# A change to a kernel

A Trainium2 kernel in raw Bass. Each change is traced through the code before it is run; then its result is given, and at the end why.

## The inputs

From the reference program:

~~~python
kernel_name = 'mk_gnn_resnorm_d2_gnn_r8_bd3a6d'
~~~

The reference program's inputs, by name, type and shape:

~~~text
x: float32 [12500, 32]
src: int32 [400000]
dst: int32 [400000]
edge_attr_2: float32 [400000, 2]
edge_attr_3: float32 [400000, 3]
edge_weight: float32 [400000]
L0_gnn_weight: float32 [9, 32, 32]
L0_gnn_root_w: float32 [32, 32]
L0_gnn_root_b: float32 [32]
L1_gnn_w1: float32 [1, 64]
L1_gnn_b1: float32 [64]
L1_gnn_w2: float32 [64, 384]
L1_gnn_b2: float32 [384]
~~~

## The kernel

This version passes the check below. Parts that the changes do not touch are left out, as marked.

~~~python
from contextlib import ExitStack
import concourse.bass as bass
from concourse import mybir
ALU = mybir.AluOpType
ACT = mybir.ActivationFunctionType
F32 = mybir.dt.float32
I32 = mybir.dt.int32
AX_X = mybir.AxisListType.X
P = 128
N = 12500
E = 400000
C = 32
T = E // P
G = 5
U = 5
B = T // (G * U)
TPP = 25
PL = T // TPP
WINDOW = 64
NP, NJ = 125, 100
TW = 6
HID = 64
R = 384
MUL = 8
ROW = 96
EPS = 1e-5
SLOTS = 3
CREDIT = U
SLOT = [u % SLOTS for u in range(U)]
AGO = [u - max(w for w in range(u - U, u) if SLOT[w % U] == SLOT[u]) for u in range(U)]
def back(g, u, k):
    return (g, u - k) if u >= k else (g - 1, u - k + U)
def place(g, u):
    return (g, u) if u < U else (g + 1, u - U)
def done(g, u):
# ... lines 36 to 41 stand in the diff
def build_program(nc, x, src, dst, edge_attr_2, edge_attr_3, edge_weight, weight0, root_w, root_b,
                  w1, b1, w2, b2, out):
    spans_dram = nc.dram_tensor("spans_dram", (PL, TW), F32).ap()
    table_dram = nc.dram_tensor("table_dram", (N, ROW), F32).ap()
    with ExitStack() as whole:
        def sbuf(name, shape, dtype=F32, scope=whole):
            return scope.enter_context(nc.sbuf_tensor(name, shape, dtype))
        keep = {
            "acc": sbuf("acc", [P, 12800]),
            "rel_t": sbuf("rel_t", [P, T]),
            "rho_t": sbuf("rho_t", [P, T, 3]),
            "nodes": sbuf("nodes", [P, NJ * C]),
# ... lines 54 to 67 left out
def unit_edges(array, i, u0, n):
    part = array[bass.ds(i * (U * EDGES) + u0 * EDGES, n * EDGES)]
    return part.rearrange("(u p j) -> p u j", u=n, j=G)
def unit_vectors(array, i, n):
    part = array[bass.ds(i * (U * EDGES), U * EDGES)]
    return part.rearrange("(u p j) c -> p u (j c)", u=U, j=G)
def load_passes(eng, keep):
    return eng.value_load(keep["span_i"][0:1, 0:1], min_val=0, max_val=N - 1) // WINDOW + 1
def start_passes(dve, keep, step, steps):
    dve.tensor_scalar(keep["window"][:, :], keep["iota"][:, :], -float(WINDOW), None, ALU.add)
    dve.tensor_scalar(keep["base_now"][:, :], keep["base_f"][0:1, :], -float(WINDOW), None, ALU.add).then_inc(step, 1)
    dve.wait_ge(step, steps + 1)
    return steps + 1
def next_pass(dve, keep, step, before):
    dve.tensor_scalar(keep["window"][:, :], keep["window"][:, :], float(WINDOW), None, ALU.add)
    dve.tensor_scalar(keep["base_now"][:, :], keep["base_now"][:, :], float(WINDOW), None, ALU.add).then_inc(step, 1)
# ... lines 84 to 87 left out
def load_offsets(nc, keep, first, n=U):
    row = keep["base_i"][0:1, bass.ds(first, n)]
    _, values = nc.values_load_multi_w_load_instructions(row, engines=(mybir.EngineType.DVE,), min_val=0, max_val=N,
                                                         skip_runtime_bounds_check_because="first destinations are node numbers, and clamped to N")
    return values
def load_indices(sp, src, idx, idx_landed, half, i):
    u0, n = ((0, 3), (3, 2))[half]
    sp.dma_start(idx[half][:, :, :], unit_edges(src, i, u0, n)).then_inc(idx_landed[half], 16)
def gather_unit(pool, table, idx, rows, width, u, gathers_begun, rows_landed):
    pool.sem_inc(gathers_begun, 1)
# ... lines 98 to 107 left out
def variance(dve, square, var, link):
    link(dve.tensor_reduce(var, square, AX_X, ALU.add))
    return dve.tensor_scalar(var, var, 1.0 / C, EPS, ALU.mult, ALU.add)
def scale(dve, part, var, approx, half, link):
    link(dve.reciprocal(approx, approx))
    link(dve.tensor_tensor(half, approx, var, ALU.mult))
    link(dve.scalar_tensor_tensor(out=half, in0=half, scalar=-0.5, in1=approx, op0=ALU.mult, op1=ALU.mult))
    link(dve.scalar_tensor_tensor(out=var, in0=half, scalar=1.5, in1=approx, op0=ALU.add, op1=ALU.mult))
    return dve.tensor_tensor(part, part, var.unsqueeze(2).to_broadcast(list(part.shape)), ALU.mult)
def spline_layer(nc, keep, x, src, dst, edge_attr_2, edge_attr_3, weight0, root_w, root_b, spans_dram, table_dram):
    acc, rel_t, rho_t, nodes, ident, base_f, idx = (keep[k] for k in ("acc", "rel_t", "rho_t", "nodes", "ident", "base_f", "idx"))
    K = 9 * C
# ... lines 120 to 125 stand in the diff
            return ctx.enter_context(nc.sbuf_tensor(name, shape, dtype))
        def psum(name, shape):
            return ctx.enter_context(nc.psum_tensor(name, shape, F32))
        def ring(name, shape, dtype=F32, n=SLOTS):
            return [sbuf(f"{name}{k}", shape, dtype) for k in range(n)]
# ... lines 131 to 148 stand in the diff
        bias, ones = sbuf("bias", [1, 4, C]), sbuf("ones", [1, NP])
        mid_r, mid_b, mid_w = sbuf("mid_r", [P, 4]), sbuf("mid_b", [1, 1]), sbuf("mid_w", [CH, 3])
        turned = ring("turned", [P, Q * C], n=2)
        turned_x = [turned[n][:, 0:4 * NP] for n in range(2)]
        count = ring("count", [NP, 2, Q // 2], n=2)
# ... lines 154 to 168 stand in the diff
        rw_turned, rw_ready, x_turned, x_copied = sem("rw_turned"), sem("rw_ready"), sem("x_turned"), sem("x_copied")
        root_ready, root_used = sem("root_ready"), sem("root_used")
        wk_landed, wk_ready = sem("wk_landed"), sem("wk_ready")
        idx_landed = [sem("l0_idx_a_landed"), sem("l0_idx_b_landed")]
        gathers_begun, window_ready, stream_landed, drained = sem("l0_gathers_begun"), sem("l0_window_ready"), sem("stream_landed"), sem("drained")
        rows_landed = [sem(f"l0_rows_landed{n}") for n in range(U)]
        basis_ready, spread_ready, hot_ready, near_ready = sem("basis_ready"), sem("spread_ready"), sem("l0_hot_ready"), sem("near_ready")
        summed, sums_ready, msg_ready, added = sem("summed"), sem("sums_ready"), sem("l0_msg_ready"), sem("l0_added")
        flat_ready, folded, folds_begun = sem("flat_ready"), sem("folded"), sem("folds_begun")
# ... lines 178 to 184 left out
        def _(sp):
# ... lines 186 to 189 left out
            for lo, hi in ROWSPLIT:
                sp.dma_start(dst_i[lo:hi, :], by_batch[lo:hi, :]).then_inc(dst_landed, 16)
# ... lines 192 to 195 left out
            for lo, hi in ROWSPLIT:
                sp.dma_start(nodes[lo:hi, :], by_node[lo:hi, :]).then_inc(nodes_landed, 16)
            for c in range(3):
                sp.dma_start(wk[0:CH, c, 0:C], weight0[3 * c:3 * c + 3].rearrange("k i o -> (k i) o")).then_inc(wk_landed, 16)
            def load_streams(i):
                sp.dma_start(dst_s[:, :, :], unit_edges(dst, i, 0, U)).then_inc(stream_landed, 16)
                sp.dma_start(pos_s[:, :, :], unit_vectors(edge_attr_2, i, 2)).then_inc(stream_landed, 16)
                sp.dma_start(vec_s[:, :, :], unit_vectors(edge_attr_3, i, 3)).then_inc(stream_landed, 16)
            load_streams(0)
# ... lines 205 to 210 left out
            with sp.Fori(0, passes) as p:
                def body(i, after):
                    g = p * B + i
                    for h, (u0, u1) in enumerate(((0, 3), (3, U))):
# ... lines 215 to 220 stand in the diff
            for h in range(2):
                sp.wait_ge(idx_landed[h], passes * (B * 16) + 16)
            sp.wait_ge(stream_landed, passes * (B * 48) + 48)
            sp.sem_inc(drained, 1)
            by_node = table_dram.rearrange("(p j) w -> p (j w)", p=NP)
            for n, (q0, q) in enumerate(PARTS):
                cols = slice(q0 * ROW, (q0 + q) * ROW)
                sp.wait_ge(table_ready, n + 1)
                for lo, hi in ROWSPLIT:
                    sp.dma_start(by_node[lo:hi, cols], table[lo:hi, cols]).then_inc(table_stored, 16)
            sp.wait_ge(table_stored, 32 * CHUNKS)
        @block.gpsimd
        def _(pool):
            pool.memset(ident[:, :], 0.0).then_inc(ident_made, 1)
# ... lines 235 to 245 left out
            with pool.Fori(0, passes * B - 1) as g:
                for u in range(U):
                    pool.wait_ge(spread_ready, done(g, u))
# ... lines 249 to 252 left out
        def _(dve):
            steps = [0]
            def link(ins):
                steps[0] += 1
                ins.then_inc(step, 1)
                dve.wait_ge(step, steps[0])
            dve.memset(rws[:, :], 0.0)
            link(dve.memset(wk[:, :, :], 0.0))
# ... lines 261 to 268 stand in the diff
            blocks = rw[:, :].rearrange("p (q c) -> p q c", c=C)
            link(dve.tensor_tensor(rw[:, :], x_ps[0][:, 0:P], ident[:, :], ALU.add))
            link(dve.tensor_reduce(mid_r[:, :], blocks, AX_X, ALU.add))
            link(dve.tensor_scalar(mid_r[:, :], mid_r[:, :], 1.0 / C, None, ALU.mult))
            dve.tensor_tensor(blocks, blocks, mid_r[:, :].unsqueeze(2).to_broadcast([P, 4, C]), ALU.subtract).then_inc(rw_ready, 1)
            dve.wait_ge(bias_landed, 16)
            link(dve.tensor_reduce(mid_b[:, :], bias[:, 0, :], AX_X, ALU.add))
            link(dve.tensor_scalar(mid_b[:, :], mid_b[:, :], 1.0 / C, None, ALU.mult))
            dve.tensor_tensor(bias[:, :, :], bias[:, :, :], mid_b[:, :].unsqueeze(2).to_broadcast([1, 4, C]), ALU.subtract).then_inc(rw_ready, 1)
            dve.wait_ge(dst_landed, 32)
            by_unit = dst_i.rearrange("p (u e) -> p u e", e=EDGES)
            dve.tensor_reduce(spans[:, 0:U], by_unit, AX_X, ALU.min)
            link(dve.tensor_reduce(span5[:, :], by_unit, AX_X, ALU.max))
# ... lines 282 to 288 stand in the diff
            dve.tensor_tensor(wk[0:CH, :, 0:C], wk[0:CH, :, 0:C], mid_w[:, :].unsqueeze(2).to_broadcast([CH, 3, C]), ALU.subtract).then_inc(wk_ready, 1)
            dve.wait_ge(base_landed, 16)
            first = base_f[:, :].rearrange("e (b w) -> e b w", w=TW)
            link(dve.tensor_reduce(widest[:, :], first[0:1, :, U], AX_X, ALU.max))
# ... lines 293 to 296 left out
            def prepare(g, i):
                def chain(ins, k):
                    ins.then_inc(prep, 1)
                    dve.wait_ge(prep, g * STEPS + k)
                tiles = bass.ds(i * UG, UG)
                rel = rel_t[:, tiles].rearrange("e (u j) -> e u j", j=G)
                pos = pos_s[:, :, :].rearrange("e u (j c) -> e (u j) c", c=2)
                vec = vec_s[:, :, :].rearrange("e u (j c) -> e (u j) c", c=3)
                f = factors[:, :, :].rearrange("e t (c k) -> e t c k", k=3)
                dve.wait_ge(stream_landed, g * 48 + 48)
                dve.tensor_copy(rel, dst_s[:, :, :])
# ... lines 308 to 313 stand in the diff
                chain(dve.tensor_scalar(f[:, :, :, 2], pos, 0.0, None, ALU.max), 3)
                chain(dve.tensor_tensor(f[:, :, :, 1], f[:, :, :, 0], f[:, :, :, 2], ALU.add), 4)
                chain(dve.tensor_scalar(f[:, :, :, 1], f[:, :, :, 1], -1.0, 1.0, ALU.mult, ALU.add), 5)
            def directions(g, i):
# ... lines 318 to 324 stand in the diff
                chain(dve.tensor_tensor(fix[:, :], near[:, :], near[:, :], ALU.mult), 7)
                chain(dve.tensor_tensor(fix[:, :], fix[:, :], length[:, :], ALU.mult), 8)
                chain(dve.tensor_scalar(fix[:, :], fix[:, :], -0.5, 1.5, ALU.mult, ALU.add), 9)
                chain(dve.tensor_tensor(fix[:, :], near[:, :], fix[:, :], ALU.mult), 10)
# ... lines 329 to 337 stand in the diff
                dve.tensor_tensor(hot[s][:, :, :], window_ps.unsqueeze(1).to_broadcast([P, G, WINDOW]),
                                  rel_t[:, bass.ds(i * UG + u * G, G)].unsqueeze(2).to_broadcast([P, G, WINDOW]), ALU.is_equal
                                  ).then_inc(hot_ready, 1)
                dve.wait_ge(basis_ready, done(g, u))
                dve.wait_ge(rows_landed[u], g * (16 * G) + 16 * G)
                dve.tensor_tensor(spread[s][:, :, 0:K].rearrange("e t (k c) -> e t k c", c=C),
                                  basis[s].unsqueeze(3).to_broadcast([P, G, 9, C]),
                                  rows[u][:, :, :].unsqueeze(2).to_broadcast([P, G, 9, C]), ALU.mult).then_inc(spread_ready, 1)
            def add(g, u, offset):
                dve.wait_ge(msg_ready, g + 2)
                dve.wait_ge(added, g * U + (u + CREDIT))
                at = acc[0:C + 1, bass.ds(offset, WINDOW)]
                dve.tensor_tensor(at, at, msg_ps[0:C + 1, u * WINDOW:(u + 1) * WINDOW], ALU.add).then_inc(added, 1)
            dve.sem_inc(summed, CREDIT)
            dve.sem_inc(msg_ready, 1)
            dve.sem_inc(added, CREDIT)
            LAG = 2
            with dve.Fori(0, passes) as p:
                next_pass(dve, keep, step, p * 2 + steps[0])
                dve.tensor_copy(window_ps, keep["window"][:, :]).then_inc(window_ready, 1)
                dve.wait_ge(window_ready, p + 1)
# ... lines 359 to 389 stand in the diff
                ins.then_inc(normal_step, 1)
                dve.wait_ge(normal_step, linked[0])
            for n in range(CHUNKS + 2):
                if n < CHUNKS:
                    b, q = n % 2, PARTS[n][1]
                    agg = agg_ps[b][0:NP, 0:2, 0:(q // 2) * (C + 1)].rearrange("p h (q c) -> p h q c", c=C + 1)
# ... lines 396 to 399 left out
                    dve.tensor_tensor(own.rearrange("p (h q) c -> p h q c", h=2), agg[:, :, :, 0:C],
                                      some.unsqueeze(3).to_broadcast([NP, 2, q // 2, C]), ALU.mult).then_inc(agg_used, 1)
                    dve.wait_ge(agg_used, n + 1)
                    dve.tensor_tensor(part_of(nodes, n), part_of(nodes, n), own, ALU.add).then_inc(centred, 1)
# ... lines 404 to 414 left out
        def _(pe):
            pe.wait_ge(ident_made, 2)
            pe.wait_ge(rw_landed, 64)
            pe.transpose(x_ps[0][:, 0:P], rws[:, :], ident[:, :]).then_inc(rw_turned, 1)
            pe.wait_ge(nodes_landed, 32)
            pe.wait_ge(rw_ready, 3)
            for m in range(len(GROUPS) + 1):
                if m < len(GROUPS):
# ... lines 423 to 425 left out
                    for k in range(steps):
                        last = pe.transpose(x_ps[m % 2][:, k * NP:(k + 1) * NP], nodes[0:NP, (j0 + 4 * k) * C:(j0 + 4 * k + 4) * C], ident[0:NP, 0:NP])
                    last.then_inc(x_turned, 1)
                if m >= 1:
# ... lines 430 to 433 left out
                    pe.matmul(root_ps[n % 2][0:NP, 0:steps * P].rearrange("p (k w) -> p k w", w=P), ones[:, :],
                              bias[:, :, :].rearrange("o q c -> o (q c)").unsqueeze(1).to_broadcast([1, steps, P]), start=True, stop=False,
                              skip_group_check=True)
                    for k in range(steps):
                        last = pe.matmul(root_ps[n % 2][0:NP, k * P:(k + 1) * P], turned_x[n % 2][:, k * NP:(k + 1) * NP], rw[:, :],
                                         start=False, stop=True, skip_group_check=True)
                    last.then_inc(root_ready, 1)
            pe.wait_ge(wk_ready, 2)
            pe.sem_inc(folded, CREDIT)
# ... lines 443 to 461 stand in the diff
                pe.wait_ge(added, g * U + CREDIT)
                for c in range(3):
                    m = CH + (c == 2)
# ... lines 465 to 482 stand in the diff
                    body(i, False, False)
                body(B - 1, False, True)
            pe.wait_ge(added, passes * (B * U) + CREDIT)
            pe.sem_inc(adds_done, 1)
            for n, (q0, qn) in enumerate(PARTS):
                if n >= 2:
                    pe.wait_ge(agg_used, n - 1)
                for q in range(qn):
                    h, at = q // (qn // 2), (q % (qn // 2)) * (C + 1)
                    j = q0 + q
                    last = pe.transpose(agg_ps[n % 2][0:NP, h, at:at + C + 1], acc[0:C + 1, j:j + NJ * (NP - 1) + 1:NJ],
                                        ident[0:C + 1, 0:C + 1])
                last.then_inc(agg_turned, 1)
        @block.scalar
        def _(act):
            act.wait_ge(ident_made, 2)
            act.activation(acc[0:C + 1, HALF:], ident[0:C + 1, 64:65].to_broadcast([C + 1, 12800 - HALF]), ACT.Copy).then_inc(acc_zeroed, 1)
            for m in range(len(GROUPS) + 1):
                if m < len(GROUPS):
                    w = GROUPS[m][1] * NP
# ... lines 503 to 505 left out
                    act.activation(turned_x[m % 2][:, 0:w], x_ps[m % 2][:, 0:w], ACT.Copy).then_inc(x_copied, 1)
                if m >= 1:
                    j0, steps = GROUPS[m - 1]
                    act.wait_ge(root_ready, m)
                    act.activation(nodes[0:NP, j0 * C:j0 * C + steps * P], root_ps[(m - 1) % 2][0:NP, 0:steps * P], ACT.Copy).then_inc(root_used, 1)
            act.sem_inc(flat_ready, CREDIT)
# ... lines 512 to 551 stand in the diff
                    act.activation(sq[n % 2][:, 0:PARTS[n][1], :], part_of(nodes, n), ACT.Square).then_inc(squared, 1)
                if 1 <= n <= CHUNKS:
                    b, q = (n - 1) % 2, PARTS[n - 1][1]
                    act.wait_ge(var_ready, n)
                    act.activation(rootv[b][:, 0:q], var[b][:, 0:q], ACT.Sqrt).then_inc(root_taken, 1)
                if n >= 2:
                    q0, q = PARTS[n - 2]
                    here = table[:, q0 * ROW:(q0 + q) * ROW].rearrange("p (q k w) -> p q k w", k=6, w=16)
                    part = part_of(nodes, n - 2)
                    act.wait_ge(normal, n - 1)
                    act.activation(here[:, :, 0, 0:MUL], part[:, :, 0:MUL], ACT.Copy)
                    by_place = part[:, :, MUL:].rearrange("p q (v o) -> p q o v", o=3)
                    act.activation(here[:, :, 1:4, 0:MUL], by_place, ACT.Copy)
                    act.activation(here[:, :, 4:6, 0:MUL], by_place[:, :, 0:2, :], ACT.Copy).then_inc(table_ready, 1)
            act.wait_ge(agg_turned, CHUNKS)
            act.activation(acc[0:48, 0:HALF], ident[0:48, 64:65].to_broadcast([48, HALF]), ACT.Copy)
def tensor_edges(nc, keep, src, table_dram, edge_weight, w1, b1, w2, b2):
    acc, rel_t, rho_t, ident, idx = keep["acc"], keep["rel_t"], keep["rho_t"], keep["ident"], keep["idx"]
# ... lines 570 to 572 left out
    OUTS = 16 + 3 * MUL
    I17 = 17
    HALF = 16 * I17
    X, Y = 3, G - 3
    with ExitStack() as ctx:
        def sbuf(name, shape, dtype=F32):
            return ctx.enter_context(nc.sbuf_tensor(name, shape, dtype))
        def ring(name, shape, dtype=F32):
            return [sbuf(f"{name}{n}", shape, dtype) for n in range(SLOTS)]
        def psum(name, shape):
            return ctx.enter_context(nc.psum_tensor(name, shape, F32))
# ... lines 584 to 587 left out
        DIST = ((0, 3), (3, U))
        dist = [dist_ab[HID * h:HID * (h + 1), (u - DIST[h][0]) * G * P:(u - DIST[h][0] + 1) * G * P] for u, h in enumerate((0, 0, 0, 1, 1))]
        hidden = ring("hidden", [P, G * P])
        hot = ring("hot1", [P, G, WINDOW])
# ... lines 592 to 601 left out
        sums_ps = [psum(f"sums1_ps{n}", [P, 512]) for n in range(SLOTS)]
        TURN = 320
# ... lines 604 to 614 left out
        along_ready, full_ready, summed, red_ready = sem("along_ready"), sem("full_ready"), sem("l1_summed"), sem("red_ready")
        turned, added = sem("l1_turned"), sem("l1_added")
        block = ctx.enter_context(nc.Block())
        def load_dist(eng, i, h):
            u0, u1 = DIST[h]
# ... lines 620 to 624 left out
        def _(sp):
            for h in range(2):
                sp.sem_inc(idx_landed[h], 16)
# ... lines 628 to 635 left out
            with sp.Fori(0, passes) as p:
                def body(i, after):
                    g = p * B + i
                    for h, (u0, u1) in enumerate(DIST):
                        for u in range(u0, u1):
                            sp.wait_ge(rows_landed[u], (g + 1) * (16 * G))
                        load_indices(sp, src, idx, idx_landed, h, after)
# ... lines 643 to 647 left out
            sp.sem_inc(indices_done, 1)
        @block.gpsimd
        def _(pool):
            pool.sem_inc(prods_ready[1], CREDIT)
            passes = load_passes(pool, keep)
            with pool.Fori(0, passes) as p:
                with pool.Fori(0, B) as i:
                    g = p * B + i
                    for u in range(U):
                        pool.wait_ge(prods_ready[1], g * U + (u - U + 1 + CREDIT))
# ... lines 658 to 661 left out
        def _(act):
            act.activation(acc[0:48, 6400:], ident[0:48, 64:65].to_broadcast([48, 6400]), ACT.Copy).then_inc(acc_clear, 1)
            act.wait_ge(w_landed, 96)
            act.sem_inc(hidden_ready, CREDIT)
            passes = load_passes(act, keep)
            with act.Fori(0, passes) as p:
                act.wait_ge(window_ready, p + 2)
                def body(i, after):
                    g = p * B + i
                    for u in range(U):
                        s = SLOT[u]
                        tiles = bass.ds(i * (U * G) + u * G, G)
                        act.wait_ge(full_ready, freed(g, u))
                        act.activation(rho5[s][:, :, 0:3], rho_t[:, tiles, :], ACT.Copy)
                        act.activation(rho5[s][:, :, 3:5], rho_t[:, tiles, 0:2], ACT.Copy).then_inc(rho_ready, 1)
                        h = 0 if u < DIST[0][1] else 1
                        act.wait_ge(dist_landed[h], (g + 1) * 16)
                        act.wait_ge(radial_ready[1], freed(g, u))
                        act.activation(hidden[s][0:HID, :].rearrange("h (j p) -> h j p", p=P), dist[u].rearrange("h (p j) -> h j p", j=G), ACT.Relu, bias=b1c[HID * h:HID * (h + 1), 0:1],
                                       scale=w1c[HID * h:HID * (h + 1), 0:1]
                                       ).then_inc(hidden_ready, 1)
                        act.wait_ge(summed, freed(g, u))
                        for j in range(G):
                            last = act.activation(hot[s][:, j, :], keep["window"][:, :], ACT.Abs,
                                                  bias=rel_t[:, bass.ds(i * (U * G) + (u * G + j), 1)], scale=-1.0)
                        last.then_inc(apart_ready, 1)
                        act.wait_ge(apart_ready, done(g, u))
                        act.activation(hot[s][:, :, :], hot[s][:, :, :], ACT.Relu, bias=one[:, 0:1], scale=-1.0).then_inc(hot_ready, 1)
                        if u + 1 in (DIST[0][1], DIST[1][1]):
                            act.wait_ge(hidden_ready, done(g, u) + CREDIT)
                            load_dist(act, after, h)
# ... lines 693 to 697 left out
            act.sem_inc(dists_done, 1)
        @block.tensor
        def _(pe):
            pe.wait_ge(w_ready, 1)
            for h in range(2):
                pe.sem_inc(radial_ready[h], CREDIT)
            passes = load_passes(pe, keep)
            def radials(g, u):
                s = SLOT[u]
                pe.wait_ge(hidden_ready, done(g, u) + CREDIT)
                for h, (j0, tiles) in enumerate(((0, X), (X, Y))):
                    pe.wait_ge(prods_ready[h], g * U + (u + CREDIT))
# ... lines 710 to 712 left out
            def sum_edges(g, u):
                s = SLOT[u]
                pe.wait_ge(full_ready, done(g, u) + CREDIT)
                pe.wait_ge(hot_ready, done(g, u))
                pe.wait_ge(added, freed(g, u))
                for j in range(G):
                    for k in range(2):
                        last = pe.matmul(sums_ps[s][k * WINDOW:(k + 1) * WINDOW, 0:HALF], hot[s][:, j, :],
                                         prods[s][:, j, MUL + 16 * k:MUL + 16 * (k + 1), :].rearrange("e o i -> e (o i)"),
                                         start=(j == 0), stop=(j == G - 1))
                last.then_inc(summed, 1)
            def turn(g, u):
                s = SLOT[u]
                pe.wait_ge(red_ready, done(g, u))
                for k in range(2):
                    last = pe.matmul(sums_ps[s][k * 32:(k + 1) * 32, TURN:TURN + WINDOW], red[s][:, :], ident[:, k * WINDOW:(k + 1) * WINDOW],
                                     start=True, stop=True)
                last.then_inc(turned, 1)
            with pe.Fori(0, passes) as p:
                radials(p * B, 0)
                def body(i, first, last):
                    g = p * B + i
                    for u in range(U):
                        if u + 1 < U:
                            radials(g, u + 1)
                        elif not last:
                            radials(g + 1, 0)
                        sum_edges(g, u)
                        if u >= 1 or not first:
                            turn(*back(g, u, 1))
                    if last:
                        turn(g, U - 1)
# ... lines 745 to 749 left out
        def _(dve):
# ... lines 751 to 754 left out
            dve.wait_ge(w_zero, SLOTS + 1)
# ... lines 756 to 760 left out
            K = HID + 1
# ... lines 762 to 771 left out
            dve.wait_ge(w_zero, SLOTS + 2)
            dve.scalar_tensor_tensor(out=pb[:, :, 0:MUL], in0=r11[:, :, :, 0], scalar=k0, in1=pb[:, :, 0:MUL], op0=ALU.mult,
                                     op1=ALU.add).then_inc(w_ready, 1)
            dve.sem_inc(added, CREDIT)
            dve.sem_inc(prods_ready[0], CREDIT)
            dve.sem_inc(full_ready, CREDIT)
            dve.sem_inc(summed, CREDIT)
# ... lines 779 to 781 left out
            def inputs_a(g, i, u):
# ... lines 783 to 785 left out
                dve.wait_ge(rho_ready, done(g, u))
# ... lines 787 to 792 left out
            def inputs_b(g, u):
                s = SLOT[u]
                comp = rows[u][:, :, :].rearrange("e t (k w) -> e t k w", w=16)
                dve.wait_ge(dots_ready, done(g, u))
                dve.tensor_reduce(comp[:, :, 0, MUL:16], dots[:, :, :, :].rearrange("e t o v -> e t v o"), AX_X, ALU.add)
                dve.wait_ge(turns_ready, done(g, u))
                dve.tensor_tensor(comp[:, :, 1:4, MUL:16], turn_a[:, :, :, :], turn_b[:, :, :, :], ALU.subtract).then_inc(inputs_ready, 1)
            def products(g, u, h, first_of=None):
                s = SLOT[u]
                j0, tiles = ((0, X), (X, Y))[h]
                if h == 0:
                    dve.wait_ge(inputs_ready, done(g, u))
                    dve.wait_ge(summed, freed(g, u))
                dve.wait_ge(radial_ready[h], done(g, u) + CREDIT)
# ... lines 807 to 810 left out
                for j in range(tiles):
                    rb = radial[h][:, j, RA:R].rearrange("e (u i) -> e u i", i=16).unsqueeze(2).to_broadcast([P, MUL, 3, 16])
                    last = dve.tensor_tensor(prods[s][:, j0 + j, 16:OUTS, 0:16].rearrange("e (u o) i -> e u o i", o=3), rb,
                                             comp[:, j, 1:4, :].unsqueeze(1).to_broadcast([P, MUL, 3, 16]), ALU.mult)
                last.then_inc(prods_ready[h], 1)
                return offset
            def reduce_along(g, u):
                for h in range(2):
                    dve.wait_ge(prods_ready[h], done(g, u) + CREDIT)
                dve.tensor_reduce(along[:, :, :], prods[SLOT[u]][:, :, 0:MUL, 0:16], AX_X, ALU.add).then_inc(along_ready, 1)
            def spread_along(g, u):
                s = SLOT[u]
                VEC3 = [P, G, MUL, 3]
                dve.wait_ge(along_ready, done(g, u))
# ... lines 825 to 827 left out
            def reduce_sums(g, u):
                s = SLOT[u]
                dve.wait_ge(summed, done(g, u) + CREDIT)
                dve.tensor_reduce(red[s][:, 0:16], sums_ps[s][:, 0:HALF].rearrange("w (o i) -> w o i", i=I17), AX_X, ALU.add
                                  ).then_inc(red_ready, 1)
            def add(g, u, offset):
                dve.wait_ge(turned, done(g, u))
                dve.wait_ge(added, g * U + (u + CREDIT))
                at = acc[0:48, bass.ds(offset, WINDOW)]
                dve.tensor_tensor(at, at, sums_ps[SLOT[u]][0:48, TURN:TURN + WINDOW], ALU.add).then_inc(added, 1)
            with dve.Fori(0, passes) as p:
                next_pass(dve, keep, step, p * 2 + steps)
                dve.sem_inc(window_ready, 1)
                inputs_a(p * B, 0, 0)
                inputs_b(p * B, 0)
                def body(i, first, last):
                    g = p * B + i
                    for u in range(U):
                        if not last or u + 1 < U:
                            gn, un = place(g, u + 1)
                            i_n = place(i, u + 1)[0]
                            ahead = True
                        else:
                            ahead = False
                        offset = products(g, u, 0, i * U + (u - 2) if u >= 2 or not first else None)
                        if ahead:
                            inputs_a(gn, i_n, un)
                        products(g, u, 1)
                        if ahead:
                            inputs_b(gn, un)
                        reduce_along(g, u)
                        if u >= 1 or not first:
                            reduce_sums(*back(g, u, 1))
                        spread_along(g, u)
                        if u >= 2 or not first:
                            add(*back(g, u, 2), offset)
                    if last:
                        ends = load_offsets(nc, keep, B * U - 2, 2)
                        reduce_sums(g, U - 1)
                        add(g, U - 2, ends[0])
                        add(g, U - 1, ends[1])
# ... lines 869 to 873 left out
def tensor_nodes(nc, keep, out):
    acc, nodes, ident = keep["acc"], keep["nodes"], keep["ident"]
    W = 48
    with ExitStack() as ctx:
        def ring(name, shape):
            return [ctx.enter_context(nc.sbuf_tensor(f"{name}{k}", shape, F32)) for k in range(2)]
        def sem(name):
            return ctx.enter_context(nc.semaphore(name))
        agg_ps = [ctx.enter_context(nc.psum_tensor(f"agg1_ps{n}", [P, 2, 512], F32)) for n in range(2)]
# ... lines 883 to 889 left out
        def _(pe):
            for n, (q0, qn) in enumerate(PARTS):
                if n >= 2:
                    pe.wait_ge(taken, n - 1)
                for q in range(qn):
                    h, at = q // (qn // 2), (q % (qn // 2)) * W
                    j = q0 + q
                    last = pe.transpose(agg_ps[n % 2][0:NP, h, at:at + W], acc[0:W, j:j + NJ * (NP - 1) + 1:NJ], ident[0:W, 0:W])
                last.then_inc(turned, 1)
        @block.vector
        def _(dve):
            steps = [0]
            def link(ins):
                steps[0] += 1
                ins.then_inc(step, 1)
                dve.wait_ge(step, steps[0])
            for n in range(CHUNKS + 2):
                if n < CHUNKS:
# ... lines 908 to 911 left out
                    for h in range(2):
                        agg = agg_ps[b][0:NP, h, 0:half * W].rearrange("p (q k c) -> p q k c", k=3, c=16)[:, :, 0:3:2, :]
                        part = part_of(nodes, n)[:, h * half:(h + 1) * half, :].rearrange("p q (k c) -> p q k c", c=16)
                        last = dve.tensor_tensor(part, part, agg, ALU.add)
                    last.then_inc(taken, 1)
# ... lines 917 to 921 left out
                if 1 <= n <= CHUNKS:
# ... lines 923 to 926 left out
                    variance(dve, sq[b][:, 0:q, :], var[b][:, 0:q], link).then_inc(var_ready, 1)
                if n >= 2:
                    b, q = n % 2, PARTS[n - 2][1]
                    dve.wait_ge(root_taken, n - 1)
                    scale(dve, part_of(nodes, n - 2), var[b][:, 0:q], rootv[b][:, 0:q], mean[b][:, 0:q], link).then_inc(result, 1)
        @block.scalar
        def _(act):
# ... lines 934 to 942 left out
        def _(sp):
            by_node = out.rearrange("(p j) c -> p (j c)", p=NP)
            for n, (q0, q) in enumerate(PARTS):
                cols = slice(q0 * C, (q0 + q) * C)
                sp.wait_ge(result, n + 1)
                for lo, hi in ROWSPLIT:
                    sp.dma_start(by_node[lo:hi, cols], nodes[lo:hi, cols]).then_inc(stored, 16)
# ... lines 950 to 967 left out
~~~

## The check

Each version is built for the chip and then run in the instruction-level simulator with its race detector on. The run must end, and the outputs must be finite and agree with the reference within bounds. A version can fail by a data race, a semaphore race, a deadlock, NaN or inf, wrong values, a read of memory that it has not written, or a refusal by the build. The simulator fills memory that was never written with NaN and refuses most reads of bytes that still belong to an earlier tile.

## Change 1, to the kernel above

~~~diff
--- before.py
+++ after.py
@@ -36,6 +36,8 @@
     return g * U + (u + 1)
 def freed(g, u):
     return g * U + (u - AGO[u] + 1 + CREDIT)
+def last_round(g, u):
+    return g * U + (u - U + 1 + CREDIT)
 def filled(g, u, each):
     same = [w for w in range(U) if SLOT[w] == SLOT[u]]
     return g * (len(same) * each) + (same.index(u) + 1) * each
@@ -120,6 +122,8 @@
     CH = K // 3
     UG = U * G
     STEPS = 11
+    DEEP = U
+    FOLD_LAG, COLLECT_LAG, ADD_LAG = 3, 4, 2
     HALF = 6400
     with ExitStack() as ctx:
         def sbuf(name, shape, dtype=F32):
@@ -131,18 +135,23 @@
         def sem(name):
             return ctx.enter_context(nc.semaphore(name))
         rows = ring("rows", [P, G, C], n=U)
-        spread = ring("spread", [P, G, K + 1])
-        hot = ring("hot", [P, G, WINDOW])
-        flat = ring("flat", [WINDOW, K + 1])
+        shared = sbuf("shared", [P, NJ * ROW])
+        table = shared[0:NP, :]
+        A, H = G * (K + 1), G * WINDOW
+        spread = [shared[:, n * A:(n + 1) * A].rearrange("e (t k) -> e t k", k=K + 1) for n in range(DEEP)]
+        hot = [shared[:, DEEP * A + n * H:DEEP * A + (n + 1) * H].rearrange("e (t w) -> e t w", w=WINDOW) for n in range(DEEP)]
+        flat_all = sbuf("flat_all", [P, 3, K + 1])
+        HALVES = [((n % 2) * WINDOW, (n % 2 + 1) * WINDOW) for n in range(DEEP)]
+        flat = [flat_all[lo:hi, n // 2, :] for n, (lo, hi) in enumerate(HALVES)]
         sums = sbuf("sums", [CH + 1, 3, U * WINDOW])
         wk = sbuf("wk", [CH + 1, 3, C + 1])
         dst_s = sbuf("dst_s", [P, U, G], I32)
         pos_s = sbuf("pos_s", [P, U, G * 2])
         vec_s = sbuf("vec_s", [P, U, G * 3])
+        vec_kept = sbuf("vec_kept", [P, UG, 3])
         factors = sbuf("factors", [P, UG, 6])
         square = sbuf("square", [P, UG, 3])
         length, near, fix = sbuf("length", [P, UG]), sbuf("near", [P, UG]), sbuf("fix", [P, UG])
-        table = sbuf("table", [NP, NJ * ROW])
         dst_i = table[0:PL, 0:TPP * P].bitcast(I32)
         span5, spans, widest = sbuf("span5", [PL, U]), sbuf("spans", [PL, TW]), sbuf("widest", [1, 1])
         rw, rws = sbuf("rw", [P, P]), sbuf("rws", [P, P])
@@ -154,15 +163,15 @@
         mean_e = ring("mean_e", [NP, Q, C], n=2)
         sq = [turned[n][0:NP, :].rearrange("p (q c) -> p q c", c=C) for n in range(2)]
         mean, var, rootv = ring("mean", [NP, Q], n=2), ring("var", [NP, Q], n=2), ring("rootv", [NP, Q], n=2)
-        sums_all = psum("sums_all", [P, SLOTS, 512])
-        sums_ps = [sums_all[:, n, :] for n in range(SLOTS)]
+        sums_all = psum("sums_all", [P, 3, 512])
+        sums_ps = [sums_all[lo:hi, n // 2, :] for n, (lo, hi) in enumerate(HALVES)]
         pair = psum("pair", [P, 2, 512])
         msg_ps, own_ps, side_ps = psum("msg_ps", [P, 512]), psum("own_ps", [P, 512]), psum("side_ps", [P, 512])
         x_ps, root_ps = [pair[:, n, :] for n in range(2)], [msg_ps, side_ps]
-        fold_ps = [bank[:, 0:3 * WINDOW].rearrange("k (c w) -> k c w", c=3) for bank in (pair[:, 0, :], pair[:, 1, :], side_ps)]
+        fold_ps = [bank[:, 0:3 * WINDOW].rearrange("k (c w) -> k c w", c=3) for bank in (pair[:, 0, :], pair[:, 1, :], pair[:, 0, 3 * WINDOW:], pair[:, 1, 3 * WINDOW:], side_ps)]
         agg_ps = [pair, sums_all]
         window_ps = own_ps[:, 0:WINDOW]
-        basis = [own_ps[:, WINDOW + n * 9 * G:WINDOW + (n + 1) * 9 * G].rearrange("e (t k) -> e t k", k=9) for n in range(SLOTS)]
+        basis = [own_ps[:, WINDOW + n * 9 * G:WINDOW + (n + 1) * 9 * G].rearrange("e (t k) -> e t k", k=9) for n in range(DEEP)]
         dst_landed, nodes_landed, rw_landed, bias_landed = sem("dst_landed"), sem("nodes_landed"), sem("rw_landed"), sem("bias_landed")
         ident_made, zeroed, spans_ready, spans_stored = sem("ident_made"), sem("zeroed"), sem("spans_ready"), sem("spans_stored")
         base_landed, span_ready, step, prep = sem("base_landed"), sem("span_ready"), sem("l0_step"), sem("prep")
@@ -215,6 +224,8 @@
                         for u in range(u0, u1):
                             sp.wait_ge(rows_landed[u], g * (16 * G) + 16 * G)
                         load_indices(sp, src, idx, idx_landed, h, after)
+                    sp.wait_ge(prep, g * STEPS + 3)
+                    load_streams(after)
                 with sp.Fori(0, B - 1) as i:
                     body(i, i + 1)
                 body(B - 1, 0)
@@ -261,8 +272,6 @@
             dve.memset(wk[CH:CH + 1, 2, C:C + 1], 1.0).then_inc(wk_ready, 1)
             dve.sem_inc(zeroed, 1)
             dve.memset(ones[:, :], 1.0).then_inc(rw_ready, 1)
-            for n in range(SLOTS):
-                dve.memset(spread[n][:, :, K:K + 1], 1.0)
             dve.memset(acc[0:C + 1, 0:HALF], 0.0).then_inc(acc_zeroed, 1)
             dve.wait_ge(rw_turned, 1)
             dve.wait_ge(ident_made, 3)
@@ -282,7 +291,9 @@
             link(dve.tensor_tensor(span5[:, :], span5[:, :], spans[:, 0:U], ALU.subtract))
             dve.tensor_reduce(spans[:, U:U + 1], span5[:, :], AX_X, ALU.max).then_inc(spans_ready, 1)
             dve.wait_ge(spans_ready, 1)
-            dve.memset(table[:, :], 0.0)
+            link(dve.memset(shared[:, :], 0.0))
+            for n in range(DEEP):
+                dve.memset(spread[n][:, :, K:K + 1], 1.0)
             dve.wait_ge(wk_landed, 48)
             link(dve.tensor_reduce(mid_w[:, :], wk[0:CH, :, 0:C], AX_X, ALU.add))
             link(dve.tensor_scalar(mid_w[:, :], mid_w[:, :], 1.0 / C, None, ALU.mult))
@@ -308,6 +319,7 @@
                 dve.tensor_tensor(square[:, :, :], vec, vec, ALU.mult)
                 chain(dve.tensor_scalar(pos, pos, 0.0, 1.0, ALU.max, ALU.min), 1)
                 dve.tensor_tensor(rel, rel, base_f[:, bass.ds(i * TW, U)].unsqueeze(2).to_broadcast([P, U, G]), ALU.subtract)
+                dve.tensor_copy(vec_kept[:, :, :], vec)
                 dve.tensor_reduce(length[:, :], square[:, :, :], AX_X, ALU.add)
                 chain(dve.tensor_scalar(pos, pos, 2.0, -1.0, ALU.mult, ALU.add), 2)
                 dve.tensor_scalar(f[:, :, :, 0], pos, -1.0, 0.0, ALU.mult, ALU.max)
@@ -318,7 +330,7 @@
                 def chain(ins, k):
                     ins.then_inc(prep, 1)
                     dve.wait_ge(prep, g * STEPS + k)
-                vec = vec_s[:, :, :].rearrange("e u (j c) -> e (u j) c", c=3)
+                vec = vec_kept[:, :, :]
                 rho = rho_t[:, bass.ds(i * UG, UG), :]
                 dve.wait_ge(near_ready, g + 1)
                 chain(dve.reciprocal(near[:, :], near[:, :]), 6)
@@ -329,9 +341,9 @@
                 dve.tensor_tensor(rho[:, :, 0:2], vec[:, :, 1:3], fix[:, :].unsqueeze(2).to_broadcast([P, UG, 2]), ALU.mult)
                 dve.tensor_tensor(rho[:, :, 2], vec[:, :, 0], fix[:, :], ALU.mult).then_inc(prep, 1)
             def build(g, i, u):
-                s = SLOT[u]
+                s = u
                 f = factors[:, u * G:(u + 1) * G, :]
-                dve.wait_ge(summed, freed(g, u))
+                dve.wait_ge(summed, last_round(g, u))
                 dve.tensor_tensor(basis[s].rearrange("e t (a b) -> e t a b", b=3),
                                   f[:, :, 0:3].unsqueeze(3).to_broadcast([P, G, 3, 3]),
                                   f[:, :, 3:6].unsqueeze(2).to_broadcast([P, G, 3, 3]), ALU.mult).then_inc(basis_ready, 1)
@@ -359,31 +371,32 @@
                 prepare(p * B, 0)
                 for u in range(LAG):
                     build(p * B, 0, u)
-                directions(p * B, 0)
-                def body(i, first, last):
+                def body(i, adds, last):
                     g = p * B + i
-                    if not first:
-                        offsets = load_offsets(nc, keep, (i - 1) * U)
+                    if adds:
+                        offsets = load_offsets(nc, keep, (i - ADD_LAG) * U)
                     for u in range(U):
+                        if u + LAG == U:
+                            directions(g, i)
+                            if not last:
+                                prepare(g + 1, i + 1)
                         if u + LAG < U:
                             build(g, i, u + LAG)
                         elif not last:
-                            if u + LAG == U:
-                                prepare(g + 1, i + 1)
                             build(g + 1, i + 1, u + LAG - U)
-                            if u + LAG == U:
-                                directions(g + 1, i + 1)
-                        if not first:
-                            for w in ((), (0,), (1,), (2,), (3, 4))[u]:
-                                add(g - 1, w, offsets[w])
-                body(0, True, False)
+                        if adds:
+                            for w in ((), (), (0,), (1, 2), (3, 4))[u]:
+                                add(g - ADD_LAG, w, offsets[w])
+                for i in range(ADD_LAG):
+                    body(i, False, False)
                 dve.wait_ge(acc_zeroed, 2)
-                with dve.Fori(1, B - 1) as i:
-                    body(i, False, False)
-                body(B - 1, False, True)
-                ends = load_offsets(nc, keep, (B - 1) * U)
-                for u in range(U):
-                    add(p * B + (B - 1), u, ends[u])
+                with dve.Fori(ADD_LAG, B - 1) as i:
+                    body(i, True, False)
+                body(B - 1, True, True)
+                for i in range(B - ADD_LAG, B):
+                    ends = load_offsets(nc, keep, i * U)
+                    for u in range(U):
+                        add(p * B + i, u, ends[u])
             linked = [0]
             def link_n(ins):
                 linked[0] += 1
@@ -443,19 +456,20 @@
             pe.wait_ge(span_ready, 1)
             passes = load_passes(pe, keep)
             def sum_edges(g, u):
-                s = SLOT[u]
+                s = u
                 pe.wait_ge(hot_ready, done(g, u))
                 pe.wait_ge(spread_ready, done(g, u))
-                pe.wait_ge(flat_ready, freed(g, u))
+                pe.wait_ge(flat_ready, last_round(g, u))
                 for j in range(G):
-                    last = pe.matmul(sums_ps[s][0:WINDOW, 0:K + 1], hot[s][:, j, :], spread[s][:, j, :], start=(j == 0), stop=(j == G - 1))
+                    last = pe.matmul(sums_ps[s][:, 0:K + 1], hot[s][:, j, :], spread[s][:, j, :], start=(j == 0), stop=(j == G - 1))
                 last.then_inc(summed, 1)
             def fold(g, u):
                 pe.wait_ge(flat_ready, done(g, u) + CREDIT)
-                pe.wait_ge(sums_ready, freed(g, u))
+                pe.wait_ge(sums_ready, last_round(g, u))
                 pe.sem_inc(folds_begun, 1)
+                lo, hi = HALVES[u]
                 for c in range(3):
-                    last = pe.transpose(fold_ps[SLOT[u]][0:CH + 1, c, :], flat[SLOT[u]][:, c * CH:c * CH + CH + 1], ident[0:WINDOW, 0:WINDOW])
+                    last = pe.transpose(fold_ps[u][0:CH + 1, c, :], flat[u][:, c * CH:c * CH + CH + 1], ident[lo:hi, lo:hi])
                 last.then_inc(folded, 1)
             def weigh(g):
                 pe.wait_ge(sums_ready, done(g, U - 1) + CREDIT)
@@ -465,18 +479,17 @@
                     last = pe.matmul(msg_ps[0:C + 1, 0:U * WINDOW], wk[0:m, c, :], sums[0:m, c, :], start=(c == 0), stop=(c == 2))
                 last.then_inc(msg_ready, 1)
             with pe.Fori(0, passes) as p:
-                sum_edges(p * B, 0)
                 def body(i, first, last):
                     g = p * B + i
-                    for u in range(1, U):
+                    for u in range(U):
                         sum_edges(g, u)
-                        if u == 1 and not first:
+                        if u == U - 1 and not first:
                             weigh(g - 1)
-                        fold(g, u - 1)
-                    if not last:
-                        sum_edges(g + 1, 0)
-                    fold(g, U - 1)
+                        if u >= FOLD_LAG or not first:
+                            fold(*back(g, u, FOLD_LAG))
                     if last:
+                        for u in range(U - FOLD_LAG, U):
+                            fold(g, u)
                         weigh(g)
                 body(0, True, False)
                 with pe.Fori(1, B - 1) as i:
@@ -512,40 +525,32 @@
             act.sem_inc(sums_ready, CREDIT)
             act.wait_ge(span_ready, 1)
             passes = load_passes(act, keep)
-            def load_streams(g, after):
-                act.wait_ge(prep, g * STEPS + STEPS)
-                act.dma_start(dst_s[:, :, :], unit_edges(dst, after, 0, U)).then_inc(stream_landed, 16)
-                act.dma_start(pos_s[:, :, :], unit_vectors(edge_attr_2, after, 2)).then_inc(stream_landed, 16)
-                act.dma_start(vec_s[:, :, :], unit_vectors(edge_attr_3, after, 3)).then_inc(stream_landed, 16)
             def lengths(g):
                 act.wait_ge(prep, g * STEPS + 2)
                 act.activation(near[:, :], length[:, :], ACT.Sqrt).then_inc(near_ready, 1)
             with act.Fori(0, passes) as p:
-                lengths(p * B)
                 def flatten(g, u):
                     act.wait_ge(summed, done(g, u) + CREDIT)
-                    act.wait_ge(folded, freed(g, u))
-                    act.activation(flat[SLOT[u]][:, :], sums_ps[SLOT[u]][0:WINDOW, 0:K + 1], ACT.Copy).then_inc(flat_ready, 1)
+                    act.wait_ge(folded, last_round(g, u))
+                    act.activation(flat[u], sums_ps[u][:, 0:K + 1], ACT.Copy).then_inc(flat_ready, 1)
                 def collect(g, u):
                     act.wait_ge(folded, done(g, u) + CREDIT)
                     act.wait_ge(msg_ready, g + 1)
-                    act.activation(sums[:, :, u * WINDOW:(u + 1) * WINDOW], fold_ps[SLOT[u]][0:CH + 1, :, :], ACT.Copy).then_inc(sums_ready, 1)
-                flatten(p * B, 0)
-                def body(i, last):
+                    act.activation(sums[:, :, u * WINDOW:(u + 1) * WINDOW], fold_ps[u][0:CH + 1, :, :], ACT.Copy).then_inc(sums_ready, 1)
+                def body(i, first, last):
                     g = p * B + i
-                    for u in range(1, U):
+                    lengths(g)
+                    for u in range(U):
                         flatten(g, u)
-                        collect(g, u - 1)
-                        if u == 1:
-                            load_streams(g, 0 if last else i + 1)
-                        if u == 3 and not last:
-                            lengths(g + 1)
-                    if not last:
-                        flatten(g + 1, 0)
-                    collect(g, U - 1)
-                with act.Fori(0, B - 1) as i:
-                    body(i, False)
-                body(B - 1, True)
+                        if u >= COLLECT_LAG or not first:
+                            collect(*back(g, u, COLLECT_LAG))
+                    if last:
+                        for u in range(U - COLLECT_LAG, U):
+                            collect(g, u)
+                body(0, True, False)
+                with act.Fori(1, B - 1) as i:
+                    body(i, False, False)
+                body(B - 1, False, True)
             for n in range(CHUNKS + 2):
                 if n < CHUNKS:
                     act.wait_ge(centred, n + 1)
~~~

### Trace

1. Hunks in order.
- `last_round(g, u)` = 5g + u + 1.
- `DEEP` = 5, lags 3, 4, 2.
- `spread`, `hot` become five views of `shared`, which also holds `table`; `flat` five halves of `flat_all`; new `vec_kept`.
- `sums_ps` five halves of the 3 banks of `sums_all`; `fold_ps` five slots, two per `pair` bank; `basis` five slots in `own_ps`.
- SP issues `load_streams` after `prep >= 11g + 3`.
- DVE: ones columns set after the memset of `shared`; copy to `vec_kept`; `directions` reads it; `build` uses slot u; `directions` and `add` move later.
- PE: slot u, `fold` lags 3, `weigh` at u = 4, `ident[lo:hi, lo:hi]`.
- ACT: `load_streams` removed with its wait `prep >= 11g + 11`; `lengths` at the top of `body`; `collect` lags 4.

2. Space. `shared` is 9600 words; `spread` takes 5·1445 = 7225, `hot` 5·320 = 1600, together 8825. The old rings are gone, so SBUF shrinks. `basis` ends at 64 + 225 = 289 of 512. `fold_ps[2]` slices columns 192:384 of bank 0. No PSUM tensor is added. The transposes read `flat` and `ident` from the same start partition, 0 or 64, which matches a row tile position.

3. Aliasing of `shared`. `dst_i` is last read before `spans_ready`, which DVE waits for ahead of the memset; that memset is linked before the ones are written. Are the ones ordered before PE reads them? PE waits on `spread_ready`, raised by a later DVE instruction after several linked steps. After the loops ACT writes `table` behind `normal`, which follows `agg_used`, `agg_turned` and all matmuls, so the timing holds.

4. Contents of `table`. The old code zeroed it and ACT wrote only `here[:, :, k, 0:MUL]`; columns 8:16 of each group stayed 0. Now they hold `spread` and `hot` leftovers, finite numbers, and are stored to `table_dram`. In layer 1 `inputs_b` overwrites `comp[:, :, 0, MUL:16]` and `comp[:, :, 1:4, MUL:16]`. Groups 4 and 5 are read in `inputs_a`, whose lines are left out; the printed `products` line reads groups 1:4 only. No printed line consumes the leftovers.

5. Streams. Does SP overwrite `dst_s`, `pos_s`, `vec_s` too early? In `prepare` the copy of `dst_s`, `square`, the copy to `vec_kept` and both reads of `pos` for `f` are issued up to chain 3; chains 4 and 5 read `f` only. `prep >= 11g + 3` therefore follows every reader. `stream_landed` still gains 48 a batch, and the final wait `passes * (B * 48) + 48` is met. `prepare(g + 1)` at u = 3 needs the streams that SP sends after `rows_landed` of batch g; the gathers of g wait on `spread_ready` of g − 1, already raised.

6. `prep` order. DVE now runs prepare(0) 1..5, directions(0) 6..11, prepare(1) 12..16: monotone. The write of `vec_kept` in prepare(g + 1) follows the last reads in directions(g) with the `stream_landed` wait and several instructions between; chain 1 waits for 11g + 12, which includes directions' last increment. `lengths(g)` waits 11g + 2; `near` is rewritten only after directions(g − 1) ended.

7. Progress. PE order for batch g: sum0, fold(g−1,2), sum1, fold(g−1,3), sum2, fold(g−1,4), sum3, fold(g,0), sum4, weigh(g−1), fold(g,1). ACT order: lengths, flat0, collect(g−1,1), flat1, collect(g−1,2), flat2, collect(g−1,3), flat3, collect(g−1,4), flat4, collect(g,0). `weigh(g−1)` needs collect(g−1,4), which needs flat3 and fold(g−1,4), both earlier. collect(g,0) needs `msg_ready >= g + 1`, weigh(g−1). That weigh needs `added >= 5(g−1) + 5`, the adds of g − 2, issued in DVE's body g at u = 2..4, before build(g+1, 1) completes nothing that PE awaits later than them: build(g,4) at u = 2 precedes them, and the builds between need only `summed` of batch g units 0 and 1. add(g−2) needs weigh(g−2), done in PE's body g − 1. No cycle, also at the pass end, where folds 2..4, collects 1..4, weigh(B−1) and the trailing adds chain forward.

8. Byte-level slots. `sum_edges(g,u)` waits `flat_ready >= 5g + u + 1`, the flatten of (g−1,u); `flatten` waits the fold of (g−1,u); `fold` waits the collect of (g−1,u). Each slot is safe against its own previous user.

9. `sums_all` banks. Units 0 and 1 share bank 0 on partitions 0:64 and 64:128, different quadrants. The Trainium skill, "PSUM — Partial Sum Buffer", states that different quadrants of one bank may be accessed together and that the first matmul clears bits only in the quadrants it writes. This sharing stands.

10. `pair` banks. `fold_ps[0]` is bank 0 columns 0:192, `fold_ps[2]` bank 0 columns 192:384, both on partitions 0:97. Is a PE write of one kept apart from ACT's read of the other? First batch: fold(0,0) raises `folded` to 6, and collect(0,0) may start once flat4 is out, needing `folded >= 6`, `msg_ready >= 1`. PE goes on with sum4, fold(0,1), sum(1,0), fold(0,2). fold(0,2) waits `flat_ready >= 8` (flatten(0,2)) and `sums_ready >= 3`, met by the initial credit of 5. collect(0,0) raises `sums_ready` to 6, and nothing waits for 6. sum(1,0) waits `flat_ready >= 6`, flatten(0,0), and DVE's `hot_ready` and `spread_ready`; build(1,0) depends on lengths(0) and `summed`, not on collect(0,0). So PE writes bank 0 while ACT may read bank 0, in the same quadrants.

11. The same pattern holds in steady state: fold(g,2) waits only for collect(g−1,2), and fold(g,3) into bank 1 follows sum(g+1,1) with no wait on collect(g,1), which ACT issues just then. The same PSUM page states that two engines on one bank and quadrant collide even at disjoint columns, so the guard must be per bank and quadrant. In the old code each slot had a bank of its own, guarded by `freed`.

12. Transposes across row tiles. Folds into bank 0 (units 0, 2) both read partitions 0:64, folds into bank 1 (units 1, 3) both 64:128, so no two folds from different row tiles meet in one bank.

13. Weighing. The semaphores count consistently, no cycle appears, and the values hold as far as printed lines show. The one fault is the unordered PE write and ACT read in a shared `pair` bank, first at fold(0,2) against collect(0,0), missing its ordering on every schedule. The leftovers in `table` rank lower and later. The version is expected to fail with a PSUM bank conflict, a data race; it passes only if disjoint columns of a bank go unflagged.

Verdict before the run: it fails with a data race (chance of passing: 42 in 100).

### Result

The version failed with a data race.

~~~text
PsumBankConflict: PSUM bank conflict (core 0): Activation READ(pair) and the earlier PE WRITE(pair) both use PSUM bank 3, partitions 0-31, and nothing orders them: the earlier instruction is PE instruction #97 and engine Activation is only synchronized with PE instructions through #86.
Prior Instruction I-1588 :  PE Matmult out=[dt.float32@pair_set+320:[[1024, 97], [1, 64]]] in=[dt.float32@ident_set:[[128, 64], [1, 64]], dt.float32@flat_all_set+481:[[867, 64], [1, 97]]] start_tensor_calc=True stop_tensor_calc=True is_transpose=True tile_size=(64, 128) tile_position=(0, 0)  update:S[folded]++1
Current Instruction I-2033 : ACT Activation wait:S[l0_msg_ready]>=R[Activation_tmp_2030] out=[dt.float32@sums_set:[[960, 97], [320, 3], [1, 64]]] in=[dt.float32@pair_set:[[1024, 97], [1, 192]], 0, 1, 0] func=ActivationFunctionType.Copy  update:S[sums_ready]++1
~~~

## Trying a fix

Step 10 found it: the PE write at pair_set+320, fed by flat_all_set+481, is c = 2 of fold(·,2); Activation's 192 columns at pair_set are fold_ps[0]. Both lie in PSUM bank 3. The wait in fold must cover the bank's previous collect, for units 0 to 3.

~~~diff
--- before.py
+++ after.py
@@ -466,5 +466,5 @@
             def fold(g, u):
                 pe.wait_ge(flat_ready, done(g, u) + CREDIT)
-                pe.wait_ge(sums_ready, last_round(g, u))
+                pe.wait_ge(sums_ready, g * U + (u - (3, 3, 2, 2, U)[u] + 1 + CREDIT))
                 pe.sem_inc(folds_begun, 1)
                 lo, hi = HALVES[u]
~~~

Each fold now follows the collect of its bank's previous user: 3, 3, 2, 2 and 5 units back. The credit of 5 covers the first batch's negative distances. Waiting for the collect two back is acyclic: it follows the flatten of the unit two ahead, whose sum precedes this fold on PE, and an earlier weigh. All five slots and lags remain. The risk is a fault hidden later, perhaps in layer 1's use of table leftovers on left-out lines. Chance of passing: 85 in 100.

The patched version passed the check.

The run confirms that one wait in `fold` removes the reported conflict and builds no deadlock; the patched version was not run on a chip. The patch cures the fault: each write now follows the last read of its own bank. Bank 1 is mended by the same line, and no run tested it alone. It gives up the folds of units 0 to 3 running further ahead of `collect`. All slots and lags stay.

## Why change 1 failed

The rule that decides the case comes from the Trainium skill, "PSUM — Partial Sum Buffer". Two engines on one bank and quadrant collide even at disjoint columns, giving status 1004 and mostly wrong reads. A chip is harmed whenever the two overlap in time (not run).

Before the change, each slot of `fold_ps` had a bank of its own, so the `freed` wait on a slot's previous `collect` guarded the whole bank.

The trace in hindsight. Step 10 decided it, naming `fold(0,2)` against `collect(0,0)`, the units and bank in the message.

- Step 10, "nothing waits for 6", is false. `fold(1, 0)` waits `sums_ready >= last_round(1, 0)` = 6, but it comes after `fold(0, 2)`, so the finding stands.
- Step 11, "waits only for collect(g−1,2)", is false. It also waits `flat_ready >= 5g + 8`, which does not cover `collect(g, 0)`.
- Step 7, "the builds between need only `summed`", is false. `build` also waits `basis_ready` and `rows_landed[u]`. The result does not turn on this.

The result settles step 13's doubt: disjoint columns are flagged. Steps 4 and 5 rested on left-out lines (`inputs_a`, the gathers). The patched version keeps the `table` leftovers and the shared `sums_all` banks, so the check accepts them, which settles nothing about the chip. The bank 1 conflict of step 11 is not reported, and the patched version orders that bank as well.

To carry over. When a change packs several ring slots into one PSUM bank and the same 32-partition quadrants, check that each engine's access is ordered against every other engine's access to any slot there. A wait on the slot's own previous reader does not by itself cover its neighbour.
